# A change to a kernel

A Trainium2 kernel in raw Bass. Each change is traced through the code before it is run; then its result is given, and at the end why.

## The inputs

From the reference program:

~~~python
kernel_name = 'mk_adaln_ffn_d1_seqx_r2_4e4282'
~~~

The reference program's inputs, by name, type and shape:

~~~text
x: float32 [8, 512, 512]
cond_256: float32 [8, 128]
L0_cond_q_right: float32 [4, 128]
L0_cond_spectral_gate: float32 [1, 1, 1, 128]
L0_ffn_gate_w: float32 [8, 512]
L0_ffn_w1: float32 [8, 512, 512]
L0_ffn_w2: float32 [8, 512, 512]
~~~

## The kernel

This version passes the check below. Parts that the changes do not touch are left out, as marked.

~~~python
import numpy as np
from contextlib import ExitStack
import concourse.bass as bass
from concourse import mybir
FP32 = mybir.dt.float32
F32R = mybir.dt.float32r
FP16 = mybir.dt.float16
U32 = mybir.dt.uint32
I32 = mybir.dt.int32
ALU = mybir.AluOpType
ACT = mybir.ActivationFunctionType
AX = mybir.AxisListType
P = 128
B, T_SEQ, D = 8, 512, 512
N = B * T_SEQ
NT = N // P
E, F = 8, 512
CAP = N // E
C4 = D // P
F4 = F // P
S4 = CAP // P
LAST = E - 1
TG = 512
NG = N // TG
TPG = TG // P
CHUNKS = ((0, 8), (8, 16), (16, 24), (24, 32))
GW = 32
XRING = 4
KV, KA = 4, 3
KT = KV + KA
ROUNDS = 7
TC = P // E
NR = NT + 1
ZW = 3 * E
UNASSIGNED = 16.0
SPARE = CAP
EARLY = 7 * N // 8
NEPS = 1e-8
THRESHOLD = 0.9
KEY_ULP = 2.0 ** -23
ABOVE = 2.0 ** -24 * (1 + 2.0 ** -20)
G8, G9 = 2.0 ** -8, 2.0 ** -9
WIDTH, WIDTH1 = 0.25, 0.125
BINS = ([(0.0, 0.0 - G9)] + [(31 * k * G8, 31 * k * G8 - G9) for k in range(1, 8)]
        + [(1.25, 1.5 - G9), (447 * G8, 447 * G8 - G9), (2.25, 682 * G8), (745 * G8, 745 * G8 - G9), (3.375, 3.75 - G9),
           (4.375, 1228 * G8), (5.375, 1493 * G8), (6.375, 1755 * G8), (7.375, 2015 * G8), (8.5, 8.5 - WIDTH)])
TL = len(BINS) - 1
SPLIT = 1.25
NL = TL * E
def table(*columns):
    spans, at = {}, 0
    for name, width in columns:
        spans[name] = (at, at + width)
        at += width
    return spans, at
CF, NCF = table(("ident", P))
CG, NCG = table(("sel", E), ("slot", S4), ("start", KT), ("need", KT), ("step", ROUNDS * KT), ("offset", ROUNDS * KT),
                ("tops", NL))
CA, NCA = table(("same", P), ("ones", P), ("levels", NL))
CH, NCH = table(("iota", CAP), ("chunks", P), ("lower", P), ("diff", P), ("shift", P), ("nwrap", P), ("wrap", P),
                ("rowbase", 2))
QA, QB, QG = 13, 29, 45
QS = QG + E * C4
NQ = QS + 32
SA = [[1, -1, -1, -1], [1, 1, -1, 1], [1, 1, 1, -1], [1, -1, 1, 1]]
SB = [[1, 1, 1, 1], [-1, 1, -1, 1], [-1, 1, 1, -1], [-1, -1, 1, 1]]
def build(nc, xt_d, x_d, small_d, w1_d, w2_d, cf_d, cg_d, ca_d, ch_d, out_d):
    probs_d = nc.dram_tensor("probs_scratch", (N * ZW, 1), FP32, kind="Internal").ap()
    ctx = ExitStack()
    with ctx:
        ctx.enter_context(nc.allow_low_precision(reason="counts up to 256 are exact in float16"))
        def sb(name, shape, dt=FP32):
            return ctx.enter_context(nc.sbuf_tensor(name, shape, dt))
        def sem(name):
            return ctx.enter_context(nc.semaphore(name))
# ... lines 76 to 120 left out
        after = [sb(f"after{i}", [P, 2, CAP], FP16) for i in range(2)]
# ... lines 122 to 134 left out
        w2l = [sb(f"w2l{i}", [P, F4, D], F32R) for i in range(2)]
        xg = [sb("xg", [P, S4, D])[:, :, :], region[:, 0:S4 * D].rearrange("p (s d) -> p s d", s=S4)]
        xh = sb("xh", [P, C4, CAP], F32R)
        xl = sb("xl", [P, C4, CAP], F32R)
        hf = sb("hf", [P, 2, CAP])
        hh = sb("hh", [P, F4, CAP], F32R)
# ... lines 141 to 143 left out
        warm = sb("warm", [P, 1])
        ahead = xg[0][:, 0, :].bitcast(FP16)[:, 0:2 * TPG * 2 * E * (E - 1)].rearrange("p (b t e k) -> p b t e k", b=2, e=E, k=E - 1)
        mass = xg[0][:, 1, 0:TPG * 2 * E * (E - 1)].rearrange("p (t e k) -> p t e k", e=E, k=E - 1)
        lev = [sb("lev", [P, TPG * 2, NL], FP16)[:, :, :],
               xg[0][:, 2:4, :].rearrange("p s d -> p (s d)").bitcast(FP16)[:, 0:TPG * 2 * NL].rearrange("p (t l) -> p t l", l=NL)]
        parts = hf[:, :, 0:P]
        diag = ysb[:, :, :].rearrange("p s d -> p (s d)").rearrange("p (q c) -> p q c", c=P)
        bank = [ctx.enter_context(nc.psum_tensor(f"bank{i}", [P, 512], FP32)) for i in range(8)]
        xbank, hbank, ybank = bank[0:2], bank[2:4], bank[4:6]
        vbank = bank[6][:, 0:S4 * NR].rearrange("p (s r) -> p s r", r=NR)
        x0bank = lambda s: bank[(0, 1, 4, 5)[s]][:, :].rearrange("p (c n) -> p c n", c=C4)
        pbank, lbank, rbank, nbank = bank[1:3], [bank[0], bank[3]], bank[4:6], bank[7]
        fbank, kbank, cbank, obank, dbank = [bank[i] for i in (0, 3, 4, 5)], bank[6], bank[1:3], bank[3], bank[7]
        HALF = CAP // 2
        halved = lambda a, n: a[:, 2 * (n % 2):2 * (n % 2) + 2, HALF * (n // 2):HALF * (n // 2 + 1)]
        tiled = lambda a, e, n: halved(a, n) if e == 0 else a[:, n, :]
        paired = lambda a, e: a.rearrange("p (f n) -> p f n", f=2) if e == 0 else a
        starts_of = lambda n, e0, e1: (obank[:, 0:2 * (e1 - e0)] if n == 0 else
                                       dbank[:, 512 - 2 * (e1 - e0):512]).rearrange("p (e m) -> p e m", m=2)
        small_in, cf_in, cg_in, ca_in, ch_in = (sem(n) for n in ("small_in", "cf_in", "cg_in", "ca_in", "ch_in"))
        xt_in = [sem(f"xt_in{i}") for i in range(XRING)]
        w1_in = [sem(f"w1_in{i}") for i in range(2)]
        w2_in = sem("w2_in")
        out_base, probs_out = sem("out_base"), sem("probs_out")
        squares, roots = sem("squares"), sem("roots")
        rot_ready, diag_ready, fold_mm = sem("rot_ready"), sem("diag_ready"), sem("fold_mm")
# ... lines 170 to 179 left out
        after_ready, v_mm, gath_ready, slots_ready = (sem(n) for n in ("after_ready", "v_mm", "gath_ready", "slots_ready"))
        xg_in = [[sem(f"xg_in{b}{i}") for i in range(S4)] for b in range(2)]
        score_in = [sem(f"score_in{i}") for i in range(2)]
        xt_mm, x_hi, x_lo = sem("xt_mm"), sem("x_hi"), sem("x_lo")
        w1_term, w1_rot, w1_hi, w1_lo = sem("w1_term"), sem("w1_rot"), sem("w1_hi"), sem("w1_lo")
        w2_hi, w2_lo = sem("w2_hi"), sem("w2_lo")
# ... lines 186 to 190 left out
        def _(sp):
            sp.dma_start(small[:, :], small_d).then_inc(small_in, 16)
            def load_x(g):
                if g >= XRING:
                    sp.wait_ge(parts_mm, g - XRING + 1)
                sp.dma_start(xt[:, g % XRING], xt_d[g]).then_inc(xt_in[g % XRING], 16)
            def load_w1(e):
                if e >= 2:
                    sp.wait_ge(w1_rot, C4 * (e - 1))
                sp.dma_start(w1raw[:, e % 2], w1_d[e]).then_inc(w1_in[e % 2], 16)
            def load_w2(e):
                if e >= 1:
                    sp.wait_ge(w2_lo, e)
                if e == 1:
                    sp.wait_ge(xt_mm, S4)
                sp.dma_start(w2raw[:, :, :], w2_d[e]).then_inc(w2_in, 16)
            load_x(0)
            sp.dma_start(cf[:, :], cf_d).then_inc(cf_in, 16)
            load_x(1)
            sp.dma_start(ca[:, :], ca_d).then_inc(ca_in, 16)
            for g in range(2, NG):
                load_x(g)
            sp.dma_start(cg[:, :], cg_d).then_inc(cg_in, 16)
            sp.dma_start(ch[:, :], ch_d).then_inc(ch_in, 16)
            load_w1(0)
            load_w1(1)
            load_w2(0)
            sp.dma_start(out_d[0:EARLY, :], x_d[0:EARLY, :]).then_inc(out_base, 16)
            sp.wait_ge(prob_ready, len(CHUNKS))
            sp.dma_start(probs_d.rearrange("(p n) o -> p (n o)", p=P),
                         probs[:, :, :].rearrange("p t e -> p (t e)")).then_inc(probs_out, 16)
            sp.wait_ge(score_in[0], 16 * S4)
            sp.dma_start(out_d[EARLY:N, :], x_d[EARLY:N, :]).then_inc(out_base, 16)
            sp.dma_start(out_d[N:N + SPARE, :], x_d[0:SPARE, :]).then_inc(out_base, 16)
            for e in range(1, E):
                load_w2(e)
                if e + 1 < E:
                    load_w1(e + 1)
            for s in range(S4):
                sp.wait_ge(added[s], 16 * E)
        @block.gpsimd
        def _(pool):
            nc.gpsimd.memset(after[0][:, 0, :], 0.0).then_inc(blank_ready, 1)
            def gather_x(e):
                pool.wait_ge(gath_ready, e + 1)
                if e >= 2:
                    pool.wait_ge(xt_mm, C4 * (e - 1))
                for s in range(S4):
                    pool.indirect_dma_start(xg[e % 2][:, s, :], None, x_d,
                                            bass.IndirectOffsetOnAxis(gath[:, e, s:s + 1], 0)).then_inc(xg_in[e % 2][s], 16)
            def gather_scores(e):
                pool.wait_ge(slots_ready, e + 1)
                if e >= 2:
                    pool.wait_ge(y_ev, S4 * (e - 1))
                for s in range(S4):
                    pool.indirect_dma_start(score[:, e % 2, s:s + 1], None, probs_d,
                                            bass.IndirectOffsetOnAxis(pidx[:, e, s:s + 1], 0)).then_inc(score_in[e % 2], 16)
            def scatter(e, s):
                if 1 <= e < LAST and s == 0:
                    for k in range(S4):
                        pool.wait_ge(added[k], 16 * e)
                pool.wait_ge(y_ev, S4 * e + s + 1)
                pool.indirect_dma_start(out_d, bass.IndirectOffsetOnAxis(scat[:, e, s:s + 1], 0), ysb[:, s, :], None,
                                        compute_op=ALU.add if e < LAST else ALU.bypass).then_inc(added[s], 16)
            def gather_sums():
                pool.wait_ge(xt_mm, C4 * LAST)
                for k in range(S4):
                    pool.wait_ge(added[k], 16 * LAST)
                for s in range(S4):
                    pool.indirect_dma_start(xg[E % 2][:, s, :], None, out_d,
                                            bass.IndirectOffsetOnAxis(scat[:, LAST, s:s + 1], 0)).then_inc(xg_in[E % 2][s], 16)
            gather_x(0)
            gather_x(1)
            pool.wait_ge(probs_out, 16)
            gather_scores(0)
            for e in range(E):
                if e == LAST:
                    gather_sums()
                if e + 2 < E:
                    gather_x(e + 2)
                if e == 0:
                    pool.wait_ge(out_base, 48)
                for s in range(S4):
                    scatter(e, s)
                if e + 1 < E:
                    gather_scores(e + 1)
        @block.scalar
        def _(act):
            act.wait_ge(squares, 1)
            nc.scalar.activation(nrm[:, 4:6], nrm[:, 2:4], ACT.Sqrt).then_inc(roots, 1)
            def w1_first(e, j):
                if j == 0:
                    act.wait_ge(w1_in[e % 2], 16 * (e // 2 + 1))
                    act.wait_ge(w1_lo, C4 * e)
                nc.scalar.activation(w1rot[:, j, :], w1raw[:, e % 2, 0, :], ACT.Copy, scale=rot[:, j, 0:1]).then_inc(w1_term, 1)
            def w1_high(e, j):
                act.wait_ge(w1_rot, C4 * e + j + 1)
                if e >= 2:
                    act.wait_ge(h_mm, F4 * (e - 1))
                nc.scalar.activation(w1h[e % 2][:, j, :], w1rot[:, j, :], ACT.Copy).then_inc(w1_hi, 1)
            def w2_high(e):
                act.wait_ge(w2_in, 16 * (e + 1))
                if e >= 2:
                    act.wait_ge(y_mm, S4 * (e - 1))
                nc.scalar.activation(w2h[e % 2][:, :, :], w2raw[:, :, :], ACT.Copy).then_inc(w2_hi, 1)
            def x_high(e, j):
                act.wait_ge(xt_mm, C4 * e + j + 1)
                nc.scalar.activation(xh[:, j, :], xbank[j % 2][:, :], ACT.Copy).then_inc(x_hi, 1)
            def x_high0(s):
                act.wait_ge(xt_mm, s + 1)
                nc.scalar.activation(xh[:, :, s * P:(s + 1) * P], x0bank(s), ACT.Copy).then_inc(x_hi, 1)
            def hidden(e, f):
                n = F4 * e + f
                act.wait_ge(h_mm, n + 1)
                if n >= 2:
                    act.wait_ge(h_lo, n - 1)
                nc.scalar.activation(hf[:, n % 2, :], hbank[n % 2][:, :], ACT.Gelu).then_inc(h_act, 1)
                act.wait_ge(h_act, n + 1)
                if e >= 1:
                    act.wait_ge(y_mm, S4 * e)
                nc.scalar.activation(tiled(hh, e, f), paired(hf[:, n % 2, :], e), ACT.Copy).then_inc(h_hi, 1)
            def y_out(e, s):
                n = S4 * e + s
                act.wait_ge(y_mm, n + 1)
                if s == 0:
                    act.wait_ge(score_in[e % 2], 16 * S4 * (e // 2 + 1))
                if e >= 1:
                    act.wait_ge(added[s], 16 * e)
                nc.scalar.activation(ysb[:, s, :], ybank[n % 2][:, :], ACT.Copy,
                                     scale=score[:, e % 2, s:s + 1]).then_inc(y_ev, 1)
            nc.scalar.activation(warm[:, :], small[:, 0:1], ACT.Exp)
            def diagonal(j):
                if j == 0:
                    act.wait_ge(rot_ready, 1)
                    act.wait_ge(cf_in, 16)
                for i in range(C4):
                    last = nc.scalar.activation(diag[:, j * C4 + i, :], cfv("ident"), ACT.Copy, scale=rot[:, j, i:i + 1])
                last.then_inc(diag_ready, 1)
            def part_out(g):
                act.wait_ge(parts_mm, g + 1)
                if g >= 2:
                    act.wait_ge(logits_mm, g - 1)
                nc.scalar.activation(parts[:, g % 2, :], pbank[g % 2][:, 0:P], ACT.Copy).then_inc(parts_ev, 1)
            def exp(c):
                act.wait_ge(centred, c + 1)
                nc.scalar.activation(cent[:, c % 2], cent[:, c % 2], ACT.Exp).then_inc(exped, 1)
            def w1_folded(j):
                act.wait_ge(fold_mm, j + 1)
                nc.scalar.activation(w1rot[:, j, :], fbank[j][:, :], ACT.Copy).then_inc(w1_rot, 1)
            def rows_out(n, e0, e1):
                act.wait_ge(rows_mm, n + 1)
                w = e1 - e0
                nc.scalar.activation(rows[:, e0:e1, :, 0:NT],
                                     dbank[:, 0:2 * w * NT].rearrange("p (e m t) -> p e m t", m=2, t=NT),
                                     ACT.Copy).then_inc(rows_ready, 1)
                if n == 1:
                    nc.scalar.activation(begin[:, e0:e1], starts_of(n, e0, e1), ACT.Copy).then_inc(begin_ready, 1)
            g = 0
            for c, (_, hi) in enumerate(CHUNKS):
# ... lines 350 to 355 left out
            for r in range(ROUNDS):
                act.wait_ge(thr_ready, r + 1)
                if r >= 2:
                    act.wait_ge(cnt_mm, r - 1)
                for k in range(KV, KT):
                    last = nc.scalar.activation(hits[:, k, :], keys[:, :], ACT.Sign, bias=thr[:, r % 2, k:k + 1],
                                                accum_out=cnt[:, r % 2, k:k + 1])
                last.then_inc(cnt_a, 1)
                if r % 2 == 1:
                    w1_folded(r // 2)
                elif r >= 2:
                    w1_high(0, r // 2 - 1)
            w1_folded(3)
            w1_high(0, 3)
            rows_out(0, 0, 2)
            w2_high(0)
            nc.scalar.activation(warm[:, :], cfv("ident")[:, 0:1], ACT.Gelu)
            x_high0(0)
            x_high0(1)
            rows_out(1, 2, E)
            x_high0(2)
            w1_first(1, 0)
            for e in range(E):
                more = e + 1 < E
                hidden(e, 0)
                if e == 0:
                    x_high0(3)
                if more:
                    w1_first(e + 1, 1)
                hidden(e, 1)
                if more:
                    w1_high(e + 1, 0)
                hidden(e, 2)
                if more:
                    w1_high(e + 1, 1)
                    w1_first(e + 1, 2)
                hidden(e, 3)
                if more:
                    x_high(e + 1, 0)
                    x_high(e + 1, 1)
                    w1_first(e + 1, 3)
                    w1_high(e + 1, 2)
                    y_out(e, 0)
# ... lines 399 to 404 left out
                    if e + 2 < E:
                        w1_first(e + 2, 0)
                    y_out(e, 3)
        @block.vector
        def _(dve):
            steps = [0]
            def then(ins):
                steps[0] += 1
                ins.then_inc(dve_step, 1)
                dve.wait_ge(dve_step, steps[0])
            def rotate_w1(e, j):
                dst = w1rot[:, j, :]
                dve.wait_ge(w1_term, C4 * (e - 1) + j + 1)
                for i in range(1, C4):
                    ins = nc.vector.scalar_tensor_tensor(dst, w1raw[:, e % 2, i, :], rot[:, j, i:i + 1], dst,
                                                         ALU.mult, ALU.add)
                    if i < C4 - 1:
                        then(ins)
                ins.then_inc(w1_rot, 1)
            def w1_low(e, j0, j1):
                dve.wait_ge(w1_hi, C4 * e + j1)
                nc.vector.tensor_tensor(w1l[e % 2][:, j0:j1, :], w1rot[:, j0:j1, :], w1h[e % 2][:, j0:j1, :].bitcast(FP32),
                                        ALU.subtract).then_inc(w1_lo, j1 - j0)
            def w2_low(e):
                dve.wait_ge(w2_hi, e + 1)
                nc.vector.tensor_tensor(w2l[e % 2][:, :, :], w2raw[:, :, :], w2h[e % 2][:, :, :].bitcast(FP32),
                                        ALU.subtract).then_inc(w2_lo, 1)
            def x_low(e, j):
                dve.wait_ge(x_hi, C4 * e + j + 1)
                nc.vector.tensor_tensor(xl[:, j, :], xbank[j % 2][:, :], xh[:, j, :].bitcast(FP32),
                                        ALU.subtract).then_inc(x_lo, 1)
            def x_low0(s):
                dve.wait_ge(x_hi, s + 1)
                nc.vector.tensor_tensor(xl[:, :, s * P:(s + 1) * P], x0bank(s), xh[:, :, s * P:(s + 1) * P].bitcast(FP32),
                                        ALU.subtract).then_inc(x_lo, 1)
            def h_low(e, f):
                n = F4 * e + f
                dve.wait_ge(h_hi, n + 1)
                nc.vector.tensor_tensor(tiled(hl, e, f), paired(hf[:, n % 2, :], e), tiled(hh, e, f).bitcast(FP32),
                                        ALU.subtract).then_inc(h_lo, 1)
            def slots_after(e):
                if e < 2:
                    dve.wait_ge(off_mm, 1)
                    first = starts_of(0, 0, 2)[:, e]
                else:
                    dve.wait_ge(begin_ready, 1)
                    dve.wait_ge(v_mm, e - 1)
                    first = begin[:, e]
                for m in range(2):
                    last = nc.vector.tensor_scalar(after[e % 2][:, m, :], chv("iota"), first[:, m:m + 1], None, ALU.is_ge)
                last.then_inc(after_ready, 1)
            def slot_tables(e):
                dve.wait_ge(v_mm, e + 1)
                then(nc.vector.tensor_tensor(before_slot[:, :, :], vbank[:, :, 0:NT],
                                             cgv("slot").unsqueeze(2).to_broadcast([P, S4, NT]), ALU.is_le))
                then(nc.vector.tensor_reduce(tabg[:, :], before_slot[:, :, :], AX.X, ALU.add))
                nc.vector.tensor_tensor(gath[:, e, :], tabg[:, :], vbank[:, :, NT], ALU.add).then_inc(gath_ready, 1)
                then(nc.vector.tensor_tensor(tabf[:, :], tabg[:, :], vbank[:, :, NT], ALU.add))
                then(nc.vector.tensor_scalar(tabg[:, :], tabf[:, :], float(N - 1), None, ALU.min))
                nc.vector.tensor_scalar(pidx[:, e, :], tabg[:, :], float(ZW), float(e), ALU.mult, ALU.add)
                then(nc.vector.scalar_tensor_tensor(tabx[:, :], tabf[:, :], float(N), cgv("slot"), ALU.is_ge, ALU.mult))
                nc.vector.tensor_tensor(scat[:, e, :], tabf[:, :], tabx[:, :], ALU.add).then_inc(slots_ready, 1)
            def count_tokens(e0, e1, edges=tb):
                w = e1 - e0
                flat = lambda x: x[:, e0:e1].rearrange("p e m t -> p (e m t)")
                for m, op in enumerate((ALU.is_lt, ALU.is_equal)):
                    ins = nc.vector.tensor_tensor(mask[:, e0:e1, m, :], key[:, :, e0:e1].rearrange("p t e -> p e t"),
                                                  edges[:, e0:e1].unsqueeze(2).to_broadcast([P, w, NT]), op)
                then(ins)
                nc.vector.tensor_tensor_scan(flat(incl), seg[:, 0:w * 2 * NT], flat(mask), 0.0, ALU.mult,
                                             ALU.add).then_inc(incl_ready, 1)
# ... lines 476 to 501 left out
            def windows(c, first):
                a = probs[:, CHUNKS[c][0]:CHUNKS[c][1], first:first + E]
                return bass.AP(a.tensor, a.offset, [a.ap[0], a.ap[1], [1, E], [1, E - 1]])
            def centre(c):
                b = c % 2
                logits = lbank[b][:, 0:TPG * 2 * GW].rearrange("p (t x) -> p t x", x=GW)[:, :, 0:E]
                dve.wait_ge(logits_mm, 2 * (c + 1))
                then(nc.vector.tensor_reduce(rmax[:, b], logits, AX.X, ALU.max))
                nc.vector.tensor_tensor(cent[:, b], logits, rmax[:, b].unsqueeze(2).to_broadcast([P, TPG * 2, E]),
                                        ALU.subtract).then_inc(centred, 1)
            def assign(c):
                b, w, sl = c % 2, TPG * 2, slice(*CHUNKS[c])
# ... lines 514 to 544 left out
            def close_keys(c):
                sl = slice(*CHUNKS[c])
                nc.vector.tensor_tensor(key[:, sl], key[:, sl], left[:, :, :], ALU.max).then_inc(key_ready, 1)
                dve.wait_ge(key_ready, c + 1)
# ... lines 549 to 567 left out
            for r in range(ROUNDS):
# ... lines 569 to 571 left out
                for k in range(KV):
                    last = nc.vector.tensor_scalar(hits[:, k, :], keys[:, :], thr[:, now, k:k + 1], None, ALU.is_ge, ALU.add,
                                                   accum_out=cnt[:, now, k:k + 1])
                last.then_inc(cnt_v, 1)
                if r == 0:
                    nc.vector.tensor_scalar(scale[:, 1:2], scale[:, 0:1], 3.0, -0.5, ALU.add, ALU.mult)
# ... lines 578 to 581 left out
                if r + 1 < ROUNDS:
                    nc.vector.tensor_tensor(nxt[:, :], base[:, now, :], table("offset", r + 1), ALU.add)
                else:
                    nc.vector.tensor_scalar(edge[:, 0:1], base[:, now, 0:1], scale[:, 1:2], top[:, 0:1], ALU.mult, ALU.add)
                dve.wait_ge(cnt_mm, r + 1)
                then(nc.vector.scalar_tensor_tensor(passed[:, :], cbank[now][:, 0:KT], 0.0, cgv("need"), ALU.add,
                                                    ALU.is_ge, accum_out=best[:, :]))
                if r + 1 < ROUNDS:
                    nc.vector.scalar_tensor_tensor(thr[:, new, :], table("step", r), best[:, :], nxt[:, :], ALU.mult,
                                                   ALU.add).then_inc(thr_ready, 1)
                    dve.wait_ge(thr_ready, r + 2)
                else:
                    nc.vector.scalar_tensor_tensor(edge[:, 1:2], scale[:, 2:3], best[:, :], edge[:, 0:1],
                                                   ALU.mult, ALU.add).then_inc(base_ready, 1)
            w1_low(0, 0, 1)
            dve.wait_ge(tb_mm, 1)
            dve.wait_ge(ch_in, 16)
            count_tokens(0, 2, kbank)
            nc.vector.tensor_copy(tb[:, :], kbank[:, 0:E])
            nc.vector.tensor_copy(rows[:, :, :, NT], chv("rowbase").unsqueeze(1).to_broadcast([P, E, 2])).then_inc(rows_ready, 1)
            slots_after(0)
            w1_low(0, 1, 2)
            slot_tables(0)
            slots_after(1)
            w1_low(0, 2, 3)
            slot_tables(1)
            w1_low(0, 3, C4)
            count_tokens(2, E)
            x_low0(0)
            x_low0(1)
            x_low0(2)
            slots_after(2)
            w2_low(0)
            for e in range(E):
                more, later = e + 1 < E, e + 2 < E
                if e >= 1:
                    w2_low(e)
                if e >= 1 and more:
                    rotate_w1(e + 1, 0)
                if e >= 1 and later:
                    slots_after(e + 2)
                h_low(e, 0)
                if e == 0:
                    x_low0(3)
                    slot_tables(2)
                    rotate_w1(1, 0)
                elif more:
                    rotate_w1(e + 1, 1)
                h_low(e, 1)
                if e == 0:
                    rotate_w1(1, 1)
                elif later:
                    slot_tables(e + 2)
                h_low(e, 2)
                if more:
                    rotate_w1(e + 1, 2)
                h_low(e, 3)
                if more:
                    x_low(e + 1, 0)
                    x_low(e + 1, 1)
                if more:
                    rotate_w1(e + 1, 3)
# ... lines 644 to 647 left out
            def y_sum(s):
                n = S4 * LAST + s
                dve.wait_ge(y_mm, n + 1)
                if s == 0:
                    dve.wait_ge(score_in[LAST % 2], 16 * S4 * (LAST // 2 + 1))
                dve.wait_ge(added[s], 16 * LAST)
                dve.wait_ge(xg_in[E % 2][s], 16 * (E // 2 + 1))
                nc.vector.scalar_tensor_tensor(ysb[:, s, :], ybank[n % 2][:, :], score[:, LAST % 2, s:s + 1], xg[E % 2][:, s, :],
                                               ALU.mult, ALU.add).then_inc(y_ev, 1)
            for s in range(S4):
                y_sum(s)
        @block.tensor
        def _(pe):
            ident = cfv("ident")
            def slot_rows(e):
                pe.wait_ge(after_ready, e + 1)
                pe.wait_ge(rows_ready, 2 if e < 2 else 3)
                if e >= 1:
                    pe.wait_ge(slots_ready, e)
                for s in range(S4):
                    for m in range(2):
                        last = nc.tensor.matmul(vbank[:, s, :], after[e % 2][:, m, s * P:(s + 1) * P], rows[:, e, m, :],
                                                start=(m == 0), stop=(m == 1))
                last.then_inc(v_mm, 1)
            def transpose_x(e, chunks):
                for s in range(S4):
                    pe.wait_ge(xg_in[e % 2][s], 16 * (e // 2 + 1))
                for j in chunks:
                    if e >= 1 and C4 * e + j >= C4 + 2:
                        pe.wait_ge(x_lo, C4 * e + j - 1)
                    elif e == 1:
                        pe.wait_ge(x_lo, C4)
                    for s in range(S4):
                        last = nc.tensor.transpose(xbank[j % 2][:, s * P:(s + 1) * P], xg[e % 2][:, s, j * P:(j + 1) * P], ident)
                    last.then_inc(xt_mm, 1)
            def transpose_x0(s):
                pe.wait_ge(xg_in[0][s], 16)
                for j in range(C4):
                    last = nc.tensor.transpose(x0bank(s)[:, j, :], xg[0][:, s, j * P:(j + 1) * P], ident)
                last.then_inc(xt_mm, 1)
            def keep_clock(n, spare, blank=None):
                at, row = (cav("ones"), chv("iota")) if blank is None else (blank[:, 0:P], blank)
                for _ in range(n):
                    nc.tensor.matmul(spare[:, :], at, row, start=True, stop=True)
            def split_product(dst, ah, al, bh, bl, first, last):
                nc.tensor.matmul(dst, ah, bh, start=first, stop=False)
                nc.tensor.matmul(dst, ah, bl, start=False, stop=False)
                return nc.tensor.matmul(dst, al, bh, start=False, stop=last)
            def layer1(e, f):
                if f == 0:
                    pe.wait_ge(w1_lo, C4 * (e + 1))
                n = F4 * e + f
                if n >= 2:
                    pe.wait_ge(h_act, n - 1)
                fs = slice(f * P, (f + 1) * P)
                dst = hbank[n % 2][:, :]
                for j in range(C4):
                    if f == 0:
                        pe.wait_ge(x_hi, C4 * e + j + 1)
                    nc.tensor.matmul(dst, w1h[e % 2][:, j, fs], xh[:, j, :], start=(j == 0), stop=False)
                    nc.tensor.matmul(dst, w1l[e % 2][:, j, fs], xh[:, j, :], start=False, stop=False)
                for j in range(C4):
                    if f == 0:
                        pe.wait_ge(x_lo, C4 * e + j + 1)
                    last = nc.tensor.matmul(dst, w1h[e % 2][:, j, fs], xl[:, j, :], start=False, stop=(j == C4 - 1))
                last.then_inc(h_mm, 1)
            def layer1_half(n):
                if n == 0:
                    pe.wait_ge(w1_lo, C4)
                if n % 2 == 0:
                    pe.wait_ge(x_hi, S4 // 2 * (1 + n // 2))
                if n >= 2:
                    pe.wait_ge(h_act, n - 1)
                ns = slice(HALF * (n // 2), HALF * (n // 2 + 1))
                for i in range(2):
                    f = 2 * (n % 2) + i
                    fs = slice(f * P, (f + 1) * P)
                    dst = hbank[n % 2][:, i * HALF:(i + 1) * HALF]
                    for j in range(C4):
                        nc.tensor.matmul(dst, w1h[0][:, j, fs], xh[:, j, ns], start=(j == 0), stop=False)
                        nc.tensor.matmul(dst, w1l[0][:, j, fs], xh[:, j, ns], start=False, stop=False)
                    if n % 2 == 0 and i == 0:
                        pe.wait_ge(x_lo, S4 // 2 * (1 + n // 2))
                    for j in range(C4):
                        last = nc.tensor.matmul(dst, w1h[0][:, j, fs], xl[:, j, ns], start=False, stop=(j == C4 - 1))
                last.then_inc(h_mm, 1)
            def layer2(e, s):
                if s == 0:
                    pe.wait_ge(w2_lo, e + 1)
                n = S4 * e + s
                if n >= 2:
                    pe.wait_ge(y_ev, n - 1)
                ss = slice(s * P, (s + 1) * P)
                for f in range(F4):
                    if e == 0:
                        if f == 0:
                            pe.wait_ge(h_lo, 2 if s < 2 else F4)
                    elif s == 0:
                        pe.wait_ge(h_lo, F4 * e + f + 1)
                    last = split_product(ybank[n % 2][:, :], hh[:, f, ss], hl[:, f, ss],
                                         w2h[e % 2][:, f, :], w2l[e % 2][:, f, :], f == 0, f == F4 - 1)
                last.then_inc(y_mm, 1)
            def gate(g):
                pe.wait_ge(xt_in[g % XRING], 16 * (g // XRING + 1))
                if g >= 2:
                    pe.wait_ge(parts_ev, g - 1)
                for j in range(C4):
                    for u in range(TPG):
                        last = nc.tensor.matmul(pbank[g % 2][u * GW:(u + 1) * GW, 0:P], gfold[:, j, :],
                                                xt[:, g % XRING, j, u * P:(u + 1) * P], start=(j == 0), stop=(j == C4 - 1))
                last.then_inc(parts_mm, 1)
            def logits_by_token(g):
                c = g // 2
                if c >= 2 and g % 2 == 0:
                    pe.wait_ge(centred, c - 1)
                pe.wait_ge(parts_ev, g + 1)
                at = g % 2 * P
                nc.tensor.transpose(lbank[c % 2][:, at:at + P], parts[:, g % 2, :], ident).then_inc(logits_mm, 1)
            def count_ahead(c):
                pe.wait_ge(ahead_ready, c + 1)
                for k in range(E - 1):
                    last = nc.tensor.matmul(rbank[c % 2][:, 0:TPG * 2 * E], cav("same"), ahead[:, c % 2, :, :, k],
                                            start=(k == 0), stop=(k == E - 2))
                last.then_inc(rank_mm, 1)
            def count_levels(c):
                pe.wait_ge(lev_ready, c + 1)
                for t in range(TPG * 2):
                    last = nc.tensor.matmul(nbank[:, 0:NL], cav("ones"), lev[c % 2][:, t, :],
                                            start=(c == 0 and t == 0), stop=(c == len(CHUNKS) - 1 and t == TPG * 2 - 1))
                last.then_inc(lev_mm, 1)
            def fold(j, i):
                term = nc.tensor.matmul(fbank[j][:, :], diag[:, j * C4 + i, :], w1raw[:, 0, i, :],
                                        start=(i == 0), stop=(i == C4 - 1))
                if i == C4 - 1:
                    term.then_inc(fold_mm, 1)
            def folds(q0, q1):
                for q in range(q0, q1):
                    fold(q // C4, q % C4)
# ... lines 786 to 815 left out
            def turn_keys(h):
                pe.wait_ge(key_ready, 2 * (h + 1))
                return nc.tensor.transpose(kbank[:, h * P:(h + 1) * P],
                                           key[:, h * TC:(h + 1) * TC, :].rearrange("p t e -> p (t e)"), ident)
# ... lines 820 to 832 left out
            keep_clock(5, nbank)
            def count_before(n, e0, e1):
                pe.wait_ge(incl_ready, n + 1)
                w = e1 - e0
                starts_out = starts_of(n, e0, e1)
                ends = incl[:, e0:e1, :, NT - 1]
                nc.tensor.matmul(starts_out, chv("lower"), ends, start=True, stop=False)
                nc.tensor.matmul(starts_out[:, :, 1], cav("ones"), ends[:, :, 0], start=False, stop=True).then_inc(off_mm, 1)
                steps_out = dbank[:, 0:2 * w * NT].rearrange("p (e m t) -> p e m t", m=2, t=NT)
                ends = incl[:, e0:e1, :, NT - 1:NT].to_broadcast([P, w, 2, NT])
                nc.tensor.matmul(steps_out, chv("diff"), incl[:, e0:e1], start=True, stop=False)
                nc.tensor.matmul(steps_out, chv("shift"), ends, start=False, stop=False)
                nc.tensor.matmul(steps_out[:, :, 1, :], chv("nwrap"), incl[:, e0:e1, 0, :], start=False, stop=False)
                nc.tensor.matmul(steps_out[:, :, 1, :], chv("wrap"), ends[:, :, 0, :],
                                 start=False, stop=True).then_inc(rows_mm, 1)
            pe.wait_ge(w1_rot, C4)
            count_before(0, 0, 2)
            keep_clock(2, cbank[1])
            slot_rows(0)
            keep_clock(9, cbank[1])
            slot_rows(1)
            keep_clock(8, cbank[1])
            transpose_x0(0)
            keep_clock(3, cbank[1])
            transpose_x0(1)
            count_before(1, 2, E)
            transpose_x0(2)
            for e in range(E):
                if e == 0:
                    layer1_half(0)
                    transpose_x0(3)
                    slot_rows(2)
                    layer1_half(1)
                    layer1_half(2)
                    layer1_half(3)
                else:
                    layer1(e, 0)
                    layer1(e, 1)
                    if e + 2 < E:
                        slot_rows(e + 2)
                    layer1(e, 2)
                    layer1(e, 3)
# ... lines 875 to 879 left out
                if e + 1 < E:
                    transpose_x(e + 1, (2, 3))
                for s in range(2 if e == 0 else 1, S4):
                    layer2(e, s)
def shape_constants():
# ... lines 885 to 919 left out
def kernel(x, cond_256, L0_cond_q_right, L0_cond_spectral_gate, L0_ffn_gate_w, L0_ffn_w1, L0_ffn_w2):
# ... lines 921 to 936 left out
    for name, a in (("xt", xt), ("x", rows), ("small", small), ("w1", w1), ("w2", w2), ("cf", cf), ("cg", cg), ("ca", ca), ("ch", ch)):
        arrays[f"in_{name}"] = a
        aps.append(nc.dram_tensor(f"in_{name}", a.shape, mybir.dt.from_np(a.dtype), kind="ExternalInput").ap())
    out = nc.dram_tensor("out", (N + SPARE, D), FP32, kind="ExternalOutput").ap()
# ... lines 941 to 944 left out
~~~

## The check

Each version is built for the chip and then run in the instruction-level simulator with its race detector on. The run must end, and the outputs must be finite and agree with the reference within bounds. A version can fail by a data race, a semaphore race, a deadlock, NaN or inf, wrong values, a read of memory that it has not written, or a refusal by the build. The simulator fills memory that was never written with NaN and refuses most reads of bytes that still belong to an earlier tile.

## Change 1, to the kernel above

~~~diff
--- before.py
+++ after.py
@@ -34,7 +34,6 @@
 ZW = 3 * E
 UNASSIGNED = 16.0
 SPARE = CAP
-EARLY = 7 * N // 8
 NEPS = 1e-8
 THRESHOLD = 0.9
 KEY_ULP = 2.0 ** -23
@@ -46,6 +45,9 @@
            (4.375, 1228 * G8), (5.375, 1493 * G8), (6.375, 1755 * G8), (7.375, 2015 * G8), (8.5, 8.5 - WIDTH)])
 TL = len(BINS) - 1
 SPLIT = 1.25
+X0_PARTS = ((slice(0, C4),), (slice(0, 2), slice(2, C4)), (slice(0, C4),), (slice(0, C4),))
+X0_DONE = ((1,), (2, 3), (4,), (5,))
+X0 = X0_DONE[-1][-1]
 NL = TL * E
 def table(*columns):
     spans, at = {}, 0
@@ -151,7 +153,7 @@
         bank = [ctx.enter_context(nc.psum_tensor(f"bank{i}", [P, 512], FP32)) for i in range(8)]
         xbank, hbank, ybank = bank[0:2], bank[2:4], bank[4:6]
         vbank = bank[6][:, 0:S4 * NR].rearrange("p (s r) -> p s r", r=NR)
-        x0bank = lambda s: bank[(0, 1, 4, 5)[s]][:, :].rearrange("p (c n) -> p c n", c=C4)
+        x0bank = lambda s, js: bank[5 if js.start else (0, 1, 4, 5)[s]][:, :].rearrange("p (c n) -> p c n", c=C4)
         pbank, lbank, rbank, nbank = bank[1:3], [bank[0], bank[3]], bank[4:6], bank[7]
         fbank, kbank, cbank, obank, dbank = [bank[i] for i in (0, 3, 4, 5)], bank[6], bank[1:3], bank[3], bank[7]
         HALF = CAP // 2
@@ -202,7 +204,7 @@
                 if e >= 1:
                     sp.wait_ge(w2_lo, e)
                 if e == 1:
-                    sp.wait_ge(xt_mm, S4)
+                    sp.wait_ge(xt_mm, X0)
                 sp.dma_start(w2raw[:, :, :], w2_d[e]).then_inc(w2_in, 16)
             load_x(0)
             sp.dma_start(cf[:, :], cf_d).then_inc(cf_in, 16)
@@ -213,15 +215,15 @@
             sp.dma_start(cg[:, :], cg_d).then_inc(cg_in, 16)
             sp.dma_start(ch[:, :], ch_d).then_inc(ch_in, 16)
             load_w1(0)
-            load_w1(1)
             load_w2(0)
-            sp.dma_start(out_d[0:EARLY, :], x_d[0:EARLY, :]).then_inc(out_base, 16)
+            sp.dma_start(out_d[0:N, :], x_d[0:N, :]).then_inc(out_base, 16)
+            sp.dma_start(out_d[N:N + SPARE, :], x_d[0:SPARE, :]).then_inc(out_base, 16)
             sp.wait_ge(prob_ready, len(CHUNKS))
             sp.dma_start(probs_d.rearrange("(p n) o -> p (n o)", p=P),
                          probs[:, :, :].rearrange("p t e -> p (t e)")).then_inc(probs_out, 16)
-            sp.wait_ge(score_in[0], 16 * S4)
-            sp.dma_start(out_d[EARLY:N, :], x_d[EARLY:N, :]).then_inc(out_base, 16)
-            sp.dma_start(out_d[N:N + SPARE, :], x_d[0:SPARE, :]).then_inc(out_base, 16)
+            for s in range(S4):
+                sp.wait_ge(xg_in[0][s], 16)
+            load_w1(1)
             for e in range(1, E):
                 load_w2(e)
                 if e + 1 < E:
@@ -234,7 +236,7 @@
             def gather_x(e):
                 pool.wait_ge(gath_ready, e + 1)
                 if e >= 2:
-                    pool.wait_ge(xt_mm, C4 * (e - 1))
+                    pool.wait_ge(xt_mm, X0 + C4 * (e - 2))
                 for s in range(S4):
                     pool.indirect_dma_start(xg[e % 2][:, s, :], None, x_d,
                                             bass.IndirectOffsetOnAxis(gath[:, e, s:s + 1], 0)).then_inc(xg_in[e % 2][s], 16)
@@ -253,7 +255,7 @@
                 pool.indirect_dma_start(out_d, bass.IndirectOffsetOnAxis(scat[:, e, s:s + 1], 0), ysb[:, s, :], None,
                                         compute_op=ALU.add if e < LAST else ALU.bypass).then_inc(added[s], 16)
             def gather_sums():
-                pool.wait_ge(xt_mm, C4 * LAST)
+                pool.wait_ge(xt_mm, X0 + C4 * (LAST - 1))
                 for k in range(S4):
                     pool.wait_ge(added[k], 16 * LAST)
                 for s in range(S4):
@@ -269,7 +271,7 @@
                 if e + 2 < E:
                     gather_x(e + 2)
                 if e == 0:
-                    pool.wait_ge(out_base, 48)
+                    pool.wait_ge(out_base, 32)
                 for s in range(S4):
                     scatter(e, s)
                 if e + 1 < E:
@@ -294,11 +296,12 @@
                     act.wait_ge(y_mm, S4 * (e - 1))
                 nc.scalar.activation(w2h[e % 2][:, :, :], w2raw[:, :, :], ACT.Copy).then_inc(w2_hi, 1)
             def x_high(e, j):
-                act.wait_ge(xt_mm, C4 * e + j + 1)
+                act.wait_ge(xt_mm, X0 + C4 * (e - 1) + j + 1)
                 nc.scalar.activation(xh[:, j, :], xbank[j % 2][:, :], ACT.Copy).then_inc(x_hi, 1)
             def x_high0(s):
-                act.wait_ge(xt_mm, s + 1)
-                nc.scalar.activation(xh[:, :, s * P:(s + 1) * P], x0bank(s), ACT.Copy).then_inc(x_hi, 1)
+                for done, js in zip(X0_DONE[s], X0_PARTS[s]):
+                    act.wait_ge(xt_mm, done)
+                    nc.scalar.activation(xh[:, js, s * P:(s + 1) * P], x0bank(s, js)[:, js], ACT.Copy).then_inc(x_hi, 1)
             def hidden(e, f):
                 n = F4 * e + f
                 act.wait_ge(h_mm, n + 1)
@@ -372,14 +375,14 @@
             nc.scalar.activation(warm[:, :], cfv("ident")[:, 0:1], ACT.Gelu)
             x_high0(0)
             x_high0(1)
-            rows_out(1, 2, E)
-            x_high0(2)
-            w1_first(1, 0)
             for e in range(E):
                 more = e + 1 < E
                 hidden(e, 0)
                 if e == 0:
+                    x_high0(2)
                     x_high0(3)
+                    rows_out(1, 2, E)
+                    w1_first(1, 0)
                 if more:
                     w1_first(e + 1, 1)
                 hidden(e, 1)
@@ -430,13 +433,15 @@
                 nc.vector.tensor_tensor(w2l[e % 2][:, :, :], w2raw[:, :, :], w2h[e % 2][:, :, :].bitcast(FP32),
                                         ALU.subtract).then_inc(w2_lo, 1)
             def x_low(e, j):
-                dve.wait_ge(x_hi, C4 * e + j + 1)
+                dve.wait_ge(x_hi, X0 + C4 * (e - 1) + j + 1)
                 nc.vector.tensor_tensor(xl[:, j, :], xbank[j % 2][:, :], xh[:, j, :].bitcast(FP32),
                                         ALU.subtract).then_inc(x_lo, 1)
             def x_low0(s):
-                dve.wait_ge(x_hi, s + 1)
-                nc.vector.tensor_tensor(xl[:, :, s * P:(s + 1) * P], x0bank(s), xh[:, :, s * P:(s + 1) * P].bitcast(FP32),
-                                        ALU.subtract).then_inc(x_lo, 1)
+                for done, js in zip(X0_DONE[s], X0_PARTS[s]):
+                    dve.wait_ge(x_hi, done)
+                    last = nc.vector.tensor_tensor(xl[:, js, s * P:(s + 1) * P], x0bank(s, js)[:, js],
+                                                   xh[:, js, s * P:(s + 1) * P].bitcast(FP32), ALU.subtract)
+                last.then_inc(x_lo, 1)
             def h_low(e, f):
                 n = F4 * e + f
                 dve.wait_ge(h_hi, n + 1)
@@ -606,11 +611,9 @@
             w1_low(0, 2, 3)
             slot_tables(1)
             w1_low(0, 3, C4)
-            count_tokens(2, E)
             x_low0(0)
             x_low0(1)
-            x_low0(2)
-            slots_after(2)
+            count_tokens(2, E)
             w2_low(0)
             for e in range(E):
                 more, later = e + 1 < E, e + 2 < E
@@ -622,16 +625,17 @@
                     slots_after(e + 2)
                 h_low(e, 0)
                 if e == 0:
+                    x_low0(2)
                     x_low0(3)
-                    slot_tables(2)
+                    slots_after(2)
                     rotate_w1(1, 0)
                 elif more:
                     rotate_w1(e + 1, 1)
                 h_low(e, 1)
+                if later:
+                    slot_tables(e + 2)
                 if e == 0:
                     rotate_w1(1, 1)
-                elif later:
-                    slot_tables(e + 2)
                 h_low(e, 2)
                 if more:
                     rotate_w1(e + 1, 2)
@@ -682,9 +686,10 @@
                     last.then_inc(xt_mm, 1)
             def transpose_x0(s):
                 pe.wait_ge(xg_in[0][s], 16)
-                for j in range(C4):
-                    last = nc.tensor.transpose(x0bank(s)[:, j, :], xg[0][:, s, j * P:(j + 1) * P], ident)
-                last.then_inc(xt_mm, 1)
+                for js in X0_PARTS[s]:
+                    for j in range(C4)[js]:
+                        last = nc.tensor.transpose(x0bank(s, js)[:, j, :], xg[0][:, s, j * P:(j + 1) * P], ident)
+                    last.then_inc(xt_mm, 1)
             def keep_clock(n, spare, blank=None):
                 at, row = (cav("ones"), chv("iota")) if blank is None else (blank[:, 0:P], blank)
                 for _ in range(n):
@@ -703,7 +708,7 @@
                 dst = hbank[n % 2][:, :]
                 for j in range(C4):
                     if f == 0:
-                        pe.wait_ge(x_hi, C4 * e + j + 1)
+                        pe.wait_ge(x_hi, X0 + C4 * (e - 1) + j + 1)
                     nc.tensor.matmul(dst, w1h[e % 2][:, j, fs], xh[:, j, :], start=(j == 0), stop=False)
                     nc.tensor.matmul(dst, w1l[e % 2][:, j, fs], xh[:, j, :], start=False, stop=False)
                 for j in range(C4):
@@ -714,8 +719,10 @@
             def layer1_half(n):
                 if n == 0:
                     pe.wait_ge(w1_lo, C4)
-                if n % 2 == 0:
-                    pe.wait_ge(x_hi, S4 // 2 * (1 + n // 2))
+                if n == 0:
+                    pe.wait_ge(x_hi, X0_DONE[1][0])
+                if n == 2:
+                    pe.wait_ge(x_hi, X0)
                 if n >= 2:
                     pe.wait_ge(h_act, n - 1)
                 ns = slice(HALF * (n // 2), HALF * (n // 2 + 1))
@@ -724,6 +731,8 @@
                     fs = slice(f * P, (f + 1) * P)
                     dst = hbank[n % 2][:, i * HALF:(i + 1) * HALF]
                     for j in range(C4):
+                        if n == 0 and i == 0 and j == 2:
+                            pe.wait_ge(x_hi, X0_DONE[1][1])
                         nc.tensor.matmul(dst, w1h[0][:, j, fs], xh[:, j, ns], start=(j == 0), stop=False)
                         nc.tensor.matmul(dst, w1l[0][:, j, fs], xh[:, j, ns], start=False, stop=False)
                     if n % 2 == 0 and i == 0:
@@ -855,14 +864,15 @@
             transpose_x0(0)
             keep_clock(3, cbank[1])
             transpose_x0(1)
-            count_before(1, 2, E)
-            transpose_x0(2)
+            keep_clock(1, cbank[1])
             for e in range(E):
                 if e == 0:
                     layer1_half(0)
+                    transpose_x0(2)
                     transpose_x0(3)
+                    count_before(1, 2, E)
+                    layer1_half(1)
                     slot_rows(2)
-                    layer1_half(1)
                     layer1_half(2)
                     layer1_half(3)
                 else:
~~~

### Trace

1. Hunks in order.
- Constants: `EARLY` goes; `X0_PARTS`, `X0_DONE` and `X0` (= 5) come. Expert 0's token block s=1 is split into chunks 0:2 and 2:4.
- `x0bank(s, js)`: bank 5 if `js.start` is nonzero, else (0,1,4,5)[s].
- SP: `load_w2(1)` waits xt_mm 5. `load_w1(1)` moves behind waits on xg_in[0][s]. The out_d base copy becomes two early DMAs, and the score_in[0] wait goes.
- Pool: xt_mm counts are rebased, and out_base 48 becomes 32.
- ACT: `x_high` and `x_high0` counts change. `x_high0(2)`, `rows_out(1,2,E)` and `w1_first(1,0)` move behind `hidden(0,0)`.
- DVE: `x_low` and `x_low0` counts change. `count_tokens(2,E)`, `x_low0(2)`, `slots_after(2)` and `slot_tables(2)` move.
- PE: `transpose_x0` has parts, `layer1` and `layer1_half` waits change, one `keep_clock` is added, and transpose 2, `count_before(1)` and `slot_rows(2)` move.

2. Names and shapes. `C4` is defined before `X0_PARTS`. `slice(0,2).start` is 0, so it takes the else branch: bank 1. `slice(2,C4).start` is 2: bank 5. `range(C4)[js]` gives 2,3. `x0bank(1,js)[:, js]` is [P,2,128], matching `xh[:, js, 128:256]`. The subtraction has one PSUM input, so it stays legal. The second part writes columns 2,3 of bank 5 and reads exactly those.

3. The xt_mm counts. Parts increment as s=0→1, s=1→2,3, s=2→4, s=3→5. That agrees with `X0_DONE`. Expert 1 then gives 6..9. `x_high(1,0)` waits 5+0+0+1=6 and `x_high(7,3)` waits 5+24+4=33; the total is 5+28=33. `gather_x(2)` waits 5 (all of xg[0] read), `gather_x(3)` waits 9 and `gather_x(7)` waits 25 (experts 0 to 5). `gather_sums` waits 5+24=29, which covers expert 6, the last reader of xg[0].

4. The x_hi and x_lo counts. `x_high0` increments once per part, 5 in total. `x_low(e,j)` and `layer1` wait `X0 + C4*(e-1)+j+1`: 6 for (1,0). x_lo still gets one increment per s, because `last.then_inc(x_lo, 1)` sits after the part loop, so it totals 4. The unchanged waits are `x_lo, C4` at e=1 and `C4*e+j-1` after it. For j=2, e=1 that is 5, meaning x_low(1,0) has finished. These remain right. Does the one increment also cover the first part's read of bank 1? VectorE's queue is strict FIFO and the second operation starts and ends behind the first, so it does.

5. Does the early write of bank 5 meet an old reader? `fbank[3]` is bank 5, read by `w1_folded(3)`. The fourth w1_rot increment is that copy, and `pe.wait_ge(w1_rot, C4)` precedes `count_before(0,...)` and so the transposes. rbank's use of bank 5 is before the folds. Closed.

6. Does `transpose_x0(3)` overwrite bank 5 while part (1, 2:4) is being read? It follows `layer1_half(0)`, whose i==0 block waits `x_lo, S4 // 2 * (1 + n // 2)` = 2. That is raised by x_low0(1)'s last part, which waited x_hi 3. Both ACT and DVE have finished with bank 5. Bank 4 for s=2 was last read by `w1_folded(2)`, also ordered.

7. Bank collisions in the split. ACT reads bank 1 at xt_mm 2 while PE writes bank 5. DVE reads bank 1 at x_hi 2 while ACT reads bank 5. DVE reads bank 5 only at x_hi 3. The PE instructions following are `keep_clock(1, cbank[1])` and layer1_half(0), both on bank 2. The cbank readers finished in the rounds. For s=2 and 3: ACT reads 4 then 5, and DVE follows one part behind by x_hi 4, 5. PE meanwhile writes bank 5 (`transpose_x0(3)`), then 7, then 3.

8. `layer1_half`. n=0 waits x_hi 2: j=0,1 over columns 0:256 need s=0 and part one of s=1. At i=0, j=2 it waits 3. i=1 and n=1 follow on the same queue. n=2 waits x_hi 5 and x_lo 4. Every moving operand is written first. ybank (4, 5) is written after n=2's x_lo wait, on the printed order; the first layer2 calls are in left-out lines.

9. `count_before(1)` in its later place. It waits incl_ready 2, raised by `count_tokens(2,E)` after x_low0(1), and neither depends on PE past transpose_x0(1). It writes bank 7, last read by rows_out(0). `slot_rows(0)` waited rows_ready 2, made of the rowbase copy and rows_out(0), so that read has ended. rows_out(1) reads bank 7 after rows_mm 2, and no later printed PE write goes there. layer1_half(1) writes bank 3 = obank, which slots_after(0) and (1) read. `slot_rows(1)` waited after_ready 2, so this is closed too.

10. Could incl share bytes with hl, now that h_low(0,0) can run before count_before(1) reads it? The declarations of incl and hl are left out. hh, xh and xl are own tensors. No overlap is shown.

11. Deadlock, by hand at e=0. PE: half(0) → transposes 2, 3 → count_before(1) → half(1) → slot_rows(2). The last waits after_ready 3, rows_ready 3 and slots_ready 2.
- ACT: hidden(0,0) after h_mm 1, x_high0(2) and (3) at xt_mm 4 and 5, rows_out(1) at rows_mm 2, w1_first(1,0) and (1,1), hidden(0,1) at h_mm 2. All of these come from PE work before slot_rows(2).
- DVE: h_low(0,0), x_low0(2), x_low0(3), slots_after(2) at begin_ready 1 and v_mm 1, which raises after_ready to 3. Then rotate_w1(1,0) at w1_term 1, h_low(0,1), and slot_tables(2) at v_mm 3, which is slot_rows(2). Then rotate_w1(1,1) feeds w1_high(1,1) after hidden(0,2).
- hidden(0,2) needs h_lo 1 and hidden(0,3) needs h_lo 2, both earlier on DVE. There is no cycle.

12. SP. `load_w1(1)` waits xg_in[0][s] ≥16 from gather_x(0), which needs gath_ready 1 from slot_tables(0). None of that needs w1raw[:,1]. Can gather_x(2)'s increments meet that wait? They come only after xt_mm 5, which PE reached after waiting for each 16. Nothing is ambiguous. load_w2(1) needs w2_lo 1 and xt_mm 5, both independent of later SP work. w1_first(1,0) waits w1_in[1]=16 and w1_lo 4, so w1rot chunk 0 is free.

13. out_base. Two DMAs give 32 in all, so `wait_ge(out_base, 32)` needs both complete. The Trainium skill's DMA page says an intermediate value proves nothing, but 32 is the total. The rows 0:N and N:N+SPARE are disjoint, and scatters start behind the wait. The removed score_in[0] wait guarded no bytes: gather_scores reads probs_d through pidx and writes score, and SP's later DMAs touch none of these.

14. Buffers after the moves. slots_after(2) writes after[0] behind v_mm 1, when slot_rows(0) has finished. `slot_tables` for e≥1 keeps its place behind h_low(e,1). rows_out(1) writes rows 2:8, disjoint from the rows 0 and 1 that were read. x_high(1,0) overwrites xh only after hidden(0,3) saw h_mm 4.

15. Weighing. Every rebased count agrees from expert 0 to 7. The riskiest new access is bank 5, used for s=1's second half and then s=3; the w1_rot 4 wait and the x_lo 2 wait close it. The residue is in left-out lines (aliases of incl and hl, and the PE and ACT lines near layer2). The forecast is that the version passes.

Verdict before the run: it passes the check (chance of passing: 90 in 100).

### Result

The version passed the check.

## Why change 1 passed

A near version failed with a data race:

~~~text
PsumBankConflict: PSUM bank conflict (core 0): Activation READ(bank1) and the earlier PE WRITE(bank1) both use PSUM bank 1, partitions 0-31, and nothing orders them: the earlier instruction is PE instruction #314 and engine Activation is only synchronized with PE instructions through #312.
Prior Instruction I-2241 :  PE Matmult out=[dt.float32@bank1_set+384:[[512, 128], [1, 128]]] in=[dt.float32@cf_set:[[128, 128], [1, 128]], dt.float32@xg_set+896:[[2048, 128], [1, 128]]] start_tensor_calc=True stop_tensor_calc=True is_transpose=True tile_size=(128, 128) tile_position=(0, 0)  update:S[xt_mm]++1
[cut]
~~~

From that version to this one (the hunks that bear on the fault; 5 others are left out):

~~~diff
--- before.py
+++ after.py
@@ -154,5 +154,5 @@
         xbank, hbank, ybank = bank[0:2], bank[2:4], bank[4:6]
         vbank = bank[6][:, 0:S4 * NR].rearrange("p (s r) -> p s r", r=NR)
-        x0bank = lambda s: bank[(0, 1, 4, 5)[s]][:, :].rearrange("p (c n) -> p c n", c=C4)
+        x0bank = lambda s, js: bank[5 if js.start else (0, 1, 4, 5)[s]][:, :].rearrange("p (c n) -> p c n", c=C4)
         pbank, lbank, rbank, nbank = bank[1:3], [bank[0], bank[3]], bank[4:6], bank[7]
         fbank, kbank, cbank, obank, dbank = [bank[i] for i in (0, 3, 4, 5)], bank[6], bank[1:3], bank[3], bank[7]
@@ -302,5 +302,5 @@
                 for done, js in zip(X0_DONE[s], X0_PARTS[s]):
                     act.wait_ge(xt_mm, done)
-                    nc.scalar.activation(xh[:, js, s * P:(s + 1) * P], x0bank(s)[:, js], ACT.Copy).then_inc(x_hi, 1)
+                    nc.scalar.activation(xh[:, js, s * P:(s + 1) * P], x0bank(s, js)[:, js], ACT.Copy).then_inc(x_hi, 1)
             def hidden(e, f):
                 n = F4 * e + f
@@ -688,5 +689,5 @@
                 for js in X0_PARTS[s]:
                     for j in range(C4)[js]:
-                        last = nc.tensor.transpose(x0bank(s)[:, j, :], xg[0][:, s, j * P:(j + 1) * P], ident)
+                        last = nc.tensor.transpose(x0bank(s, js)[:, j, :], xg[0][:, s, j * P:(j + 1) * P], ident)
                     last.then_inc(xt_mm, 1)
             def keep_clock(n, spare, blank=None):
~~~

It could most easily have broken in the split of block s=1. `x_high0(1)` starts its first part at xt_mm 2, while PE is still transposing chunks 2 and 3. In this version `bank[5 if js.start else (0, 1, 4, 5)[s]]` sends those chunks to bank 5, so ACT reads bank 1 while PE writes bank 5.

The near version used `x0bank(s)` for both parts, so all four chunks lay in bank 1. The message names PE #314, `bank1_set+384` from `xg_set+896`. That is 512+384, hence s=1, j=3, the transpose that raises xt_mm to 3. ACT was ordered only through #312, which is j=1, the xt_mm 2 increment. The Activation read is therefore the first part of `x_high0(1)`.

The columns are disjoint, yet the message faults the bank, and the Trainium skill's PSUM page gives the same rule: a bank and quadrant shared by two engines collide whatever the columns. On a chip that page predicts an error and wrong reads; not run.

Bank 5 is free for this. `pe.wait_ge(w1_rot, C4)` follows the `w1_folded(3)` read. The later `transpose_x0(3)` stands behind `layer1_half(0)`, whose wait on x_lo reaches 2 after both parts are read.

The trace in hindsight. The forecast was right. Step 7 decided it, with ACT on bank 1 at xt_mm 2 against PE on bank 5; steps 5 and 6 cleared bank 5 before and after. Recounted: xt_mm 1, 2, 3, 4, 5, then 33 at the end; `gather_x(7)` 25, `gather_sums` 29; x_lo 4 from expert 0; out_base 32. Step 10 left open whether incl and hl share bytes, and step 8 left the first `layer2` calls to left-out lines. The pass shows only that neither led to a fault in the simulator; it does not tell whether incl and hl share bytes. The near version's message confirms the danger that step 7 tested, though the trace ranked the reuse of bank 5 first in step 15, rather than the overlap inside s=1.

To carry over. When a PSUM producer is split so that a reader on another engine starts after the first part, check that the remaining parts write a different bank or a different quadrant; disjoint columns do not help. Then check that the borrowed bank's old readers and its next writer are ordered by waits.
